# A change to a kernel

A Trainium2 kernel in Tile. Each change is traced through the code before it is run; then its result is given, and at the end why.

## The inputs

From the reference program:

~~~python
kernel_name = 'mk_adj_resnorm_d2_adj_256_4917a7'
_drawn_inputs = setup_inputs
def setup_inputs(seed: int = 0):
    np.random.seed(seed)
    _w = jnp.asarray
    def _rec_inputs():
        import jax
        import jax.numpy as jnp
        _gk = jax.random.key(seed)
        x = -0.0002928 + 1 * jax.random.normal(jax.random.fold_in(_gk, 1), (8, 2048, 256), jnp.float32)
        _a = jax.random.bernoulli(jax.random.fold_in(_gk, 2), 0.00390625, (2048, 2048))
        _a = jnp.logical_or(_a, jnp.swapaxes(_a, -1, -2))
        _a = jnp.logical_or(_a, jnp.eye(2048, dtype=bool))
        adj = _a.astype(jnp.int32)
        return x, adj
    x, adj = _rec_inputs()
    def _L0_gnn_setup():
        import jax, jax.numpy as jnp
        import numpy as np
        ALPHA = 0.2
        NEG_INF = -1000000000000.0
        key = jax.random.key(seed)
        k1, k2, k3, k4, k5 = jax.random.split(key, 5)
        B, N, C_in, C_out = (8, 2048, 256, 256)
        inp = jax.random.normal(k1, (B, N, C_in), dtype=jnp.float32)
        adj = jax.random.randint(k2, (N, N), 0, 2, dtype=jnp.int32)
        limit = 1.414 * np.sqrt(6.0 / (C_in + C_out))
        W1 = jax.random.uniform(k3, (C_in, C_out), jnp.float32, -limit, limit)
        W2 = jax.random.uniform(k4, (C_in, C_out), jnp.float32, -limit, limit)
        W3 = jax.random.uniform(k5, (C_in, C_out), jnp.float32, -limit, limit)
        return {'inp': inp, 'adj': adj, 'W1': W1, 'W2': W2, 'W3': W3}
    _L0_gnn_all = _L0_gnn_setup()
    _L0_gnn_in = {k: v for k, v in _L0_gnn_all.items() if k in ('W1', 'W2', 'W3', )}
    del _L0_gnn_all
    def _L1_gnn_setup():
        import jax, jax.numpy as jnp
        import numpy as np
        IN_DIM = 256
        OUT_DIM = 64
        NUM_HEADS = 4
        ALPHA = 0.2
        NEG_INF = -9000000000000000.0
        key = jax.random.key(seed)
        k1, k2, k3, k4 = jax.random.split(key, 4)
        B, N = (4, 2048)
        h = jax.random.normal(k1, (B, N, IN_DIM), dtype=jnp.float32)
        adj = jax.random.randint(k2, (N, N), 0, 2, dtype=jnp.int32)
        W = jax.random.normal(k3, (IN_DIM, NUM_HEADS * OUT_DIM), dtype=jnp.float32) * (1.0 / np.sqrt(IN_DIM))
        a = jax.random.normal(k4, (2 * OUT_DIM,), dtype=jnp.float32) * (1.0 / np.sqrt(2 * OUT_DIM))
        return {'h': h, 'adj': adj, 'W': W, 'a': a}
    _L1_gnn_all = _L1_gnn_setup()
    _L1_gnn_in = {k: v for k, v in _L1_gnn_all.items() if k in ('W', 'a', )}
    del _L1_gnn_all
    return {
        "x": x,
        "adj": adj,
        "L0_gnn_W1": _L0_gnn_in["W1"],
        "L0_gnn_W2": _L0_gnn_in["W2"],
        "L0_gnn_W3": _L0_gnn_in["W3"],
        "L1_gnn_W": _L1_gnn_in["W"],
        "L1_gnn_a": _L1_gnn_in["a"],
    }
def setup_inputs(seed=0):
    import zlib
    import numpy as np
    out = dict(_drawn_inputs(seed))
    spreads = {}
    factors = {}
    for name, (base, spread) in spreads.items():
        noise = np.random.default_rng([zlib.crc32(name.encode()), seed]).standard_normal(out[name].shape)
        drawn = base * np.exp(spread * noise) if base else spread * noise
        out[name] = jnp.asarray(drawn.astype(out[name].dtype))
    for name, factor in factors.items():
        out[name] = (out[name] * factor).astype(out[name].dtype)
    return out
~~~

## The kernel

This version passes the check below. Parts that the changes do not touch are left out, as marked.

~~~python
import math
from collections import deque
from contextlib import ExitStack
from functools import partial
from heapq import heappop, heappush
import concourse.bass as bass
import concourse.tile as tile
from concourse import mybir
from concourse.bass import ts
from concourse.masks import make_identity
from concourse._compat import with_exitstack
F32 = mybir.dt.float32
BF16 = mybir.dt.bfloat16
I32 = mybir.dt.int32
I16 = mybir.dt.int16
I8 = mybir.dt.int8
AF = mybir.ActivationFunctionType
ALU = mybir.AluOpType
AX = mybir.AxisListType
PSUM = bass.MemoryType.PSUM
AT = bass.IndirectOffsetOnAxis
P = 128
ALPHA = 0.2
EPS = 1e-5
H = 4
D = 64
MASKED = -127.0
DOWN = 2.0**-60
UP = 2.0**60
LOWEST = -3.0e38
SLOTS = (36, 24, 22, 21, 20, 19, 19, 18, 17, 17, 16, 15, 15, 14, 13, 12)
CHUNK = 2
RING = 16
SPLIT = 16
LEAD = 5
LATE = 6
SLACK = 9
AHEAD = 2
BLOCKS = 24
SHARE = 5
FAR = float(2**16)
class Weights:
    def __init__(self, nc, const, tmp, ps_tile, w1, w2, w3, wq, a, C, tag):
        KC = C // P
        self.ident = const.tile([P, P], F32, tag="ident", name=f"{tag}ident")
        make_identity(nc, self.ident)
        self.mhalf = const.tile([P, 1], F32, tag="mhalf", name=f"{tag}mhalf")
        nc.gpsimd.memset(self.mhalf, -0.5)
        self.roots = const.tile([P, 2], F32, tag="roots", name=f"{tag}roots")
        nc.gpsimd.memset(self.roots[:, 0:1], EPS)
        nc.gpsimd.memset(self.roots[:, 1:2], -math.log(2.0) / 3.0)
        self.w3 = const.tile([P, KC, C], F32, tag="w3", name=f"{tag}w3_sb")
        self.sqs = const.tile([P, KC, C + 3 * H], F32, tag="wqs", name=f"{tag}wqs")
        self.wqs = self.sqs[:, :, H:]
        self.A = const.tile([P, KC, C], F32, tag="A", name=f"{tag}A")
        a_bc = const.tile([P, 2 * D], F32, tag="a_bc", name=f"{tag}a_bc")
        w12 = tmp.tile([P, 2, KC, C], F32, tag="t", name=f"{tag}w12")
        for t, src in ((w12[:, 0], w1), (w12[:, 1], w2), (self.w3, w3)):
            nc.scalar.dma_start(t, src.rearrange("(k p) d -> p k d", p=P))
        nc.scalar.dma_start(self.wqs[:, :, :C], wq.rearrange("(k p) d -> p k d", p=P))
        nc.scalar.dma_start(a_bc, a.rearrange("(o d) -> o d", o=1).to_broadcast([P, 2 * D]))
        self.given = w12, a_bc
        self.of = nc, tmp, ps_tile, C, tag
    def products(self):
        nc, tmp, ps_tile, C, tag = self.of
        w12, a_bc = self.given
        KC = C // P
        wT = tmp.tile([P, 2, KC, C], F32, tag="t", name=f"{tag}wT")
        for i in range(2):
            pt = ps_tile(f"{tag}ps_w{i}")
            ptv = pt[:, : KC * C].rearrange("p (k d) -> p k d", k=KC)
            for kd in range(KC):
                for kc in range(KC):
# ... lines 74 to 88 left out
        for k in range(KC):
            for j in range(2):
                prod = tmp.tile([P, H, D], F32, tag="t", name=f"{tag}wa_{k}_{j}")
# ... lines 92 to 101 left out
    def rows_of(self, nc, const, j, C):
        self.wd = const.tile([P, C // P, P], F32, tag="wd", name="wd")
        nc.gpsimd.memset(self.wd, 0.0)
        for k in range(C // P):
            nc.vector.tensor_copy(
                self.wd[:, k, :].rearrange("p (h r) -> p h r", h=H)[:, :, 0],
                self.wqs[:, k, C + (1 - j) * H : C + (2 - j) * H],
            )
@with_exitstack
def fast_path(
    ctx: ExitStack,
    tc: tile.TileContext,
    x: bass.AP,
    adj: bass.AP,
    w1: bass.AP,
    w2: bass.AP,
    w3: bass.AP,
    wq: bass.AP,
    a: bass.AP,
    out: bass.AP,
    flag: bass.AP,
):
    nc = tc.nc
    B, N, C = x.shape
    NT = N // P
    KC = C // P
    HB = B // 2
    HC = HB * C
    MOST = 2 + max(SPLIT - 1, SLOTS[0] // 2)
    HG = HB * H
    HW = HC // 2
    CD = C + H
    QW = 2 * CD
    offs = [sum(SLOTS[:t]) for t in range(NT)]
    total = sum(SLOTS)
    const = ctx.enter_context(tc.tile_pool(name="const", bufs=1))
    ring = ctx.enter_context(tc.tile_pool(name="ring", bufs=RING))
    xop = ctx.enter_context(tc.tile_pool(name="xown", bufs=2))
    xrp = ctx.enter_context(tc.tile_pool(name="xres", bufs=3))
    gp = ctx.enter_context(tc.tile_pool(name="g", bufs=2))
    wp = ctx.enter_context(tc.tile_pool(name="wide", bufs=4))
    qp = ctx.enter_context(tc.tile_pool(name="q", bufs=1))
    hsp = ctx.enter_context(tc.tile_pool(name="hs", bufs=1))
    ep = ctx.enter_context(tc.tile_pool(name="e", bufs=3))
    dp = ctx.enter_context(tc.tile_pool(name="diag", bufs=4))
    sp = ctx.enter_context(tc.tile_pool(name="small", bufs=4))
    ps = ctx.enter_context(tc.tile_pool(name="ps", bufs=4, space=PSUM))
    psa = ctx.enter_context(tc.tile_pool(name="psa", bufs=4, space=PSUM))
    def ps_tile(name):
        return ps.tile([P, 512], F32, tag="ps", name=name)
    def acc_tile(name):
        return psa.tile([P, 512], F32, tag="acc", name=name)
    def ring_tile(name):
        return ring.tile([P, CHUNK * 2 * QW], F32, tag="ring", name=name)
    def wide_tile(name):
        return wp.tile([P, 2 * QW], F32, tag="t", name=name)
    def gather(dst, table, index):
        nc.gpsimd.indirect_dma_start(
            out=dst, out_offset=None, in_=table, in_offset=AT(ap=index, axis=0),
            bounds_check=table.shape[0] - 1, oob_is_err=False,
        )
    def scatter(group, table, index, src):
        nc.gpsimd.engine_nop()
        ins = nc.gpsimd.indirect_dma_start(
            out=table, out_offset=AT(ap=index, axis=0), in_=src, in_offset=None
        )
        tc.declare_no_dep(ins.ins, group=group, reason="no row is written twice")
        tc.add_to_no_dep_group(group, ins.ins)
    xg = [tc.dram_tile([N, HC], F32, name=f"xg_{h}") for h in range(2)]
    edges = tc.dram_tile([N, N], I16, name="edges")
    x1s = [tc.dram_tile([N, HC], F32, name=f"x1s_{h}") for h in range(2)]
    qg = [tc.dram_tile([N, 2 * QW], F32, name=f"qg_{h}") for h in range(2)]
    own_d = [tc.dram_tile([N, HG], F32, name=f"own_{h}") for h in range(2)]
# ... lines 175 to 179 left out
    ident = w.ident
    twice = const.tile([P, 64], F32, tag="twice", name="twice")
# ... lines 182 to 187 left out
    count = xrp.tile([P, N], I16, tag="xr", name="count")
    nc.gpsimd.iota(count, pattern=[[1, N]], base=1, channel_multiplier=0)
    ids = const.tile([P, NT], F32, tag="ids", name="ids")
# ... lines 191 to 193 left out
    meta = gp.tile([P, NT, 8], F32, tag="g", name="meta")
    nc.gpsimd.memset(meta, 0.0)
    ones = const.tile([P, P], F32, tag="ones", name="ones")
    nc.gpsimd.memset(ones, 1.0)
    deg = const.tile([P, NT], F32, tag="deg", name="deg")
    junk = hsp.tile([P, N], BF16, tag="hs", name="junk")
    def numbered(r):
        v = r.bitcast(I16)[:, :N]
        nc.vector.scalar_tensor_tensor(v, r[:, :N].bitcast(I32), 0.0, count, ALU.is_gt, ALU.mult)
        return v
# ... lines 204 to 211 left out
    key = const.tile([P, NT], F32, tag="key", name="key")
    nc.vector.scalar_tensor_tensor(key, deg, float(N), ids, ALU.mult, ALU.subtract)
    nkey = const.tile([P, NT], F32, tag="nkey", name="nkey")
# ... lines 215 to 227 left out
    rank = const.tile([P, NT], F32, tag="rank", name="rank")
    ranki = const.tile([P, NT], I32, tag="ranki", name="ranki")
    sign = const.tile([P, NT // 2], F32, tag="sign", name="sign")
# ... lines 231 to 253 left out
    ranked = const.tile([P, 2, NT], F32, tag="ranked", name="ranked")
    for i in range(2):
        pm = ps_tile(f"ps_meta_{i}")[:, :NT]
        nc.tensor.transpose(
            pm, metas.rearrange("t (p n) -> t n p", n=8)[:, i, :], ident[:NT, :NT]
        )
        nc.vector.tensor_copy(ranked[:, i, :], pm)
    order = const.tile([P, NT], I32, tag="order", name="order")
    nc.vector.tensor_copy(order, ranked[:, 0, :])
    degs = ranked[:, 1, :]
    orderR = const.tile([P, NT, 2], I32, tag="orderR", name="orderR")
    orderP = const.tile([P, NT, 2], I32, tag="orderP", name="orderP")
    half = const.tile([P, NT, 2], F32, tag="half", name="half")
    oidx = const.tile([P, 2, 2, NT, 2], I32, tag="oidx", name="oidx")
    idx = const.tile([P, total], I32, tag="idx", name="idx")
    neg = const.tile([P, total], F32, tag="neg", name="neg")
    nc.vector.tensor_scalar(
        half.rearrange("p t r -> p (t r)"),
        ids[:, 0:1].to_broadcast([P, 2 * NT]), 63.5, None, ALU.is_gt,
    )
    for r in range(2):
        rr = slice(64 * r, 64 * r + 64)
        pr = ps_tile(f"ps_half_{r}")[:, :NT]
        for c in range(2):
            nc.tensor.matmul(
                pr[64 * c : 64 * c + 64],
                lhsT=ident[rr, rr],
                rhs=ranked[rr, 0, :],
                start=True,
                stop=True,
                tile_position=(64 * r, 64 * c),
            )
        nc.vector.tensor_copy(orderR[:, :, r], pr)
    nc.vector.scalar_tensor_tensor(orderP, orderR, 2.0, half, ALU.mult, ALU.add)
    setup.__exit__(None, None, None)
    ctx.enter_context(tc.manual_schedule(engines={mybir.EngineType.Pool}))
    def checks():
        worst = wide_tile("worst")[:, :P]
        nc.gpsimd.memset(worst, 0.0)
        bad = const.tile([P, NT + 3], F32, tag="bad", name="bad")
        found, known = bad[:, NT + 1 : NT + 2], bad[:, NT + 2 : NT + 3]
        nc.vector.tensor_scalar(bad[:, :NT], degs, 0.5, None, ALU.is_lt)
        listless = wide_tile("listless")[:, :total]
        nc.vector.tensor_scalar(listless, neg, 0.0, 0.0, ALU.is_lt, ALU.add, accum_out=found)
        nc.vector.tensor_reduce(known, degs, AX.X, ALU.add)
        nc.vector.tensor_tensor(known, known, found, ALU.add)
        nc.vector.tensor_scalar(bad[:, NT : NT + 1], known, float(total), None, ALU.not_equal)
        nc.vector.tensor_reduce(worst[:, 0:1], bad[:, : NT + 1], AX.X, ALU.max)
        yield
        pb = ps_tile("ps_bad")
        nc.tensor.transpose(pb[:, :P], worst, ident)
        yield
        most = const.tile([P, 1], F32, tag="most", name="most")
        nc.vector.tensor_reduce(most[0:1, :], pb[0:1, :P], AX.X, ALU.max)
        nc.vector.tensor_copy(flag, most[0:1, :])
        yield
        nc.vector.scalar_tensor_tensor(half, half, 2.0 * N, orderR, ALU.mult, ALU.add)
        for h in range(2):
            for j in range(2):
                nc.vector.tensor_scalar(
                    oidx[:, h, j], half, float((h * HB + j) * N), None, ALU.add
                )
    up = list(range(NT))[::-1]
    def statistics(y, name):
        st = sp.tile([P, 2, nc.vector.BN_STATS_DIM], F32, tag="st", name=f"st_{name}")
        for i in range(2):
            nc.vector.bn_stats(st[:, i, :], y[:, 2 * i : 2 * i + 2, :].rearrange("p b c -> p c b"))
            yield
        mv = st.rearrange("p i (b s) -> p (i b) s", s=3)
        return mv[:, :, 1], mv[:, :, 2]
    def root(mv, name):
        _, var = mv
        z = sp.tile([P, HB], F32, tag="z", name=f"z_{name}", bufs=2)
        nc.scalar.activation(z, var, AF.Ln, bias=w.roots[:, 0:1], scale=1.0 / C)
        nc.scalar.activation(z, z, AF.Exp, bias=w.roots[:, 1:2], scale=-0.5)
        return z
    def factors(mv, z, name):
        mean, var = mv
        rstd = sp.tile([P, HB], F32, tag="rstd", name=f"rstd_{name}")
        nc.vector.scalar_tensor_tensor(rstd, z, 1.0 / C, z, ALU.mult, ALU.mult)
        nc.vector.scalar_tensor_tensor(rstd, var, EPS * C, rstd, ALU.add, ALU.mult)
        nc.vector.scalar_tensor_tensor(
            rstd, rstd, 3.0 * 2.0 ** (-2.0 / 3.0), z, ALU.subtract, ALU.mult, reverse0=True
        )
        nmr = sp.tile([P, HB], F32, tag="nmr", name=f"nmr_{name}")
        nc.vector.scalar_tensor_tensor(nmr, mean, -1.0, rstd, ALU.mult, ALU.mult)
        return rstd, nmr
    def normalise(dst, y, b, rstd, nmr):
        nc.scalar.activation(
            dst[:, b, :], y[:, b, :], AF.Identity,
            bias=nmr[:, b : b + 1], scale=rstd[:, b : b + 1],
        )
    def due(distance, stage, *args):
        heappush(events, (clock[0] + distance, len(stamps), partial(stage, *args)))
        stamps.append(None)
    def turn(src, name, i, dst):
        pt = ps_tile(f"ps_t_{name}_{i}")
        for j in range(4):
            nc.tensor.transpose(pt[:, ts(j, P)], src[:, ts(4 * i + j, P)], ident)
        due(2, nc.scalar.copy, dst[:, ts(i, 512)], pt)
    def project(srcT, weight, name, i, distance, evict):
        pp = ps_tile(f"ps_p_{name}_{i}")
        for j in range(2):
            for k in range(KC):
                nc.tensor.matmul(
                    pp[:, ts(j, C)],
                    lhsT=srcT[:, ts((2 * i + j) * KC + k, P)],
                    rhs=weight[:, k, :],
                    start=(k == 0),
                    stop=(k == KC - 1),
                )
        due(distance, evict, i, pp)
    class Unit:
        def __init__(self, layer, h, t):
            self.layer, self.h, self.t = layer, h, t
            self.K = SLOTS[t]
            self.name = f"{layer}_{h}_{t}"
            n = self.K
            if layer == 0 and n >= SPLIT:
                n = CHUNK * ((n + 2) // (2 * CHUNK))
            elif n > RING * CHUNK * 3 // 4:
                n = -(-n // 2)
            self.parts = [(0, n), (n, self.K - n)][: 1 if n == self.K else 2]
            self.chunks = [[] for _ in self.parts]
            self.p = [None] * len(self.parts)
            self.ps = [None] * len(self.parts)
            self.m, self.s, self.diags = [], [], []
            self.xo = None
            self.ready = False
    scored, tabled = [0], [0]
    late = deque()
    events, stamps = [], []
    clock = [0]
    credits = [RING]
    jobs = deque()
    def chunk_job(u, i, c):
        k0, K = u.parts[i]
        n = min(CHUNK, K - c * CHUNK)
        r = ring_tile(f"s_{u.name}_{i}_{c}")
        table = (xg, qg)[u.layer][u.h]
        rows = r[:, : CHUNK * table.shape[1]].rearrange("p (s w) -> p s w", s=CHUNK)
        for s in range(n):
            o = offs[u.t] + k0 + c * CHUNK + s
            gather(rows[:, s, :], table[:, :], idx[:, o : o + 1])
        u.chunks[i].append((rows, n, clock[0]))
    def pump():
        while jobs and credits[0] > 0 and jobs[0][0]():
            credits[0] -= 1
            jobs.popleft()[1]()
    listed = [False] * NT
    loaded = {}
    def list_job(t):
        r = ring_tile(f"nb_{t}")
        if t in up[:3]:
            gather(r[:, :N].bitcast(I32), adj, order[:, t : t + 1])
        else:
            gather(r.bitcast(I16)[:, :N], edges[:, :], order[:, t : t + 1])
        loaded[t] = r
    def neighbours(t):
        K, o = SLOTS[t], offs[t]
        while t not in loaded:
            yield
        at = clock[0] + 4
        while clock[0] < at:
            yield
        v = loaded[t].bitcast(I16)[:, :N]
# ... lines 420 to 422 left out
        some = sp.tile([P, 8 * BLOCKS], F32, tag="some", name=f"some_{t}", bufs=1)
# ... lines 424 to 429 left out
        m = sp.tile([P, 40], F32, tag="m", name=f"m_{t}", bufs=2)
# ... lines 431 to 436 left out
        far = sp.tile([P, 40], F32, tag="far", name=f"far_{t}", bufs=2)[:, :K]
# ... lines 438 to 440 left out
        )
        listed[t] = True
    def own_rows(u):
        u.xo = xop.tile([P, HC], F32, tag="xo", name=f"xo_{u.name}")
        gather(u.xo, xg[u.h][:, :], order[:, u.t : u.t + 1])
    def before0(u):
        if u.xo is None:
            own_rows(u)
        xo = u.xo
        u.xr = xrp.tile([P, 2, HW], F32, tag="xr", name=f"xr_{u.name}")
        for r in range(2):
            for c in range(2):
                nc.sync.dma_start(
                    u.xr[64 * c : 64 * c + 64, r, :], xo[64 * r : 64 * r + 64, ts(c, HW)]
                )
        for _ in range(4):
            yield
        xT = wide_tile(f"xT_{u.name}")
        for i in range(2):
            turn(xo, f"x_{u.name}", i, xT)
            yield
        for _ in range(3):
            yield
        while scored[0] < u.index - 1:
            yield
        u.g = gp.tile([P, HC], F32, tag="g", name=f"g_{u.name}")
        for i in range(2):
            project(
                xT, w.A, f"g_{u.name}", i, 2,
                lambda i, pp: nc.scalar.copy(u.g[:, ts(i, 512)], pp),
            )
            yield
        yield
        yield
        yield
        u.ready = True
    def logits0(u):
        while not u.ready:
            yield 0
        for i, (k0, K) in enumerate(u.parts):
            n, o = f"{u.name}_{i}", offs[u.t] + k0
            last = i == len(u.parts) - 1
            if i == 0:
                both = ep.tile([P, 2, HB, MOST], F32, tag="e", name=f"e_{n}")
            e = both[:, i, :, : 1 + K + 1]
            for k in range(K):
                c, s = divmod(k, CHUNK)
                while len(u.chunks[i]) <= c:
                    yield 0
                while clock[0] < u.chunks[i][c][2] + 3:
                    yield 0
                rows = u.chunks[i][c][0]
                for b in range(HB):
                    jt = sp.tile([P, C], BF16, tag="j", name=f"j_{n}_{k}_{b}", bufs=4)
                    nc.vector.tensor_tensor_reduce(
                        out=jt,
                        in0=rows[:, s, ts(b, C)],
                        in1=u.g[:, ts(b, C)],
                        scale=1.0,
                        scalar=0.0,
                        op0=ALU.mult,
                        op1=ALU.add,
                        accum_out=e[:, b, 1 + k : 2 + k],
                    )
                yield 1
            p = e[:, :, 1 : 1 + K]
            nc.vector.scalar_tensor_tensor(p, p, ALPHA, p, ALU.mult, ALU.max)
            nc.vector.tensor_tensor(
                p, p, neg[:, o : o + K].unsqueeze(1).to_broadcast([P, HB, K]), ALU.add
            )
            v = p
            if i:
                v = e[:, :, : 1 + K]
                nc.vector.tensor_copy(e[:, :, 0], u.m[0])
            m = sp.tile([P, HG], F32, tag="m1", name=f"m_{n}")[:, :HB]
            u.m.append(m)
            nc.vector.tensor_reduce(m, v, AX.X, ALU.max)
            nc.vector.tensor_tensor(
                v, v, m.unsqueeze(2).to_broadcast([P, HB, v.shape[2]]), ALU.subtract
            )
            due(2, nc.scalar.activation, v, v, AF.Exp)
            due(4, weights0, u, i, K, e, m)
            yield 0
    def weights0(u, i, K, e, m):
        p = v = e[:, :, 1 : 1 + K]
        sm = sp.tile([P, HG], F32, tag="s1", name=f"s_{u.name}_{i}")[:, :HB]
# ... lines 527 to 540 left out
    def spread_shares(u, e):
        fs = sp.tile([P, 2, 2], F32, tag="f0", name=f"f0_{u.name}", bufs=2)
# ... lines 543 to 556 left out
    def shares(u, G):
        f = sp.tile([P, 2, HG], F32, tag="f", name=f"f_{u.name}", bufs=1)[:, :, :G]
        top = sp.tile([P, HG], F32, tag="top", name=f"top_{u.name}", bufs=1)[:, :G]
# ... lines 560 to 568 left out
        fs = sp.tile([P, 2, 2, HG // 2], F32, tag="fs", name=f"fs_{u.name}", bufs=1)
# ... lines 570 to 603 left out
    def diagonals():
        for u in units[: 2 * NT]:
            for i, (k0, K) in enumerate(u.parts):
                while u.p[i] is None:
                    yield 0
                for k in range(K):
                    diag = dp.tile([P, HB, 64], F32, tag="dg", name=f"dg_{u.name}_{i}_{k}")
                    for b in range(HB):
                        nc.scalar.activation(
                            diag[:, b, :], twice, AF.Copy, scale=u.p[i][:, b, k : k + 1]
                        )
                    u.diags.append(diag)
                    yield 1
    def sums0(u):
        u.accs = []
        for i, (k0, K) in enumerate(u.parts):
            acc = None
            for k in range(K):
                while len(u.diags) <= k0 + k:
                    yield 0
                if acc is None:
                    acc = [acc_tile(f"acc_{u.name}_{i}_{r}") for r in range(2)]
                c, s = divmod(k, CHUNK)
# ... lines 627 to 630 left out
                if i == 1 and k == 4:
                    u.hs = hsp.tile([P, HC], F32, tag="hs", name=f"hs_{u.name}")
                    for r in range(2):
                        for j in range(2):
                            nc.scalar.activation(
                                u.hs[:, ts(2 * r + j, C)], u.accs[0][r][:, ts(j, C)], AF.Copy,
                                scale=u.fs[:, r, j : j + 1],
                            )
                yield 1
            u.accs.append(acc)
    def after0(u):
        h, t, n = u.h, u.t, u.name
        def whole():
            if len(u.parts) == 2:
                for r in range(2):
                    v = u.hs[:, ts(r, HW)]
                    nc.vector.tensor_tensor(v, v, u.accs[1][r], ALU.add)
            else:
                u.hs = hsp.tile([P, HC], F32, tag="hs", name=f"hs_{u.name}")
                for r in range(2):
                    nc.scalar.copy(u.hs[:, ts(r, HW)], u.accs[0][r])
        def turn_h(i):
            if i == 0:
                u.hT = wide_tile(f"hT_{n}")
            turn(u.hs, f"h_{n}", i, u.hT)
        def project_h(i):
            if i == 0:
                u.y = wide_tile(f"y0_{n}")[:, :HC]
                u.yb = u.y.rearrange("p (b c) -> p b c", b=HB)
                u.st = sp.tile([P, 2, nc.vector.BN_STATS_DIM], F32, tag="st", name=f"st_{n}")
            project(u.hT, w.w3, f"h_{n}", i, 3, residual)
        def residual(i, pp):
            nc.vector.scalar_tensor_tensor(
                u.y[:, ts(i, 512)], pp, 0.0, u.xr[:, i, :], ALU.max, ALU.add
            )
            nc.vector.bn_stats(
                u.st[:, i, :], u.yb[:, 2 * i : 2 * i + 2, :].rearrange("p b c -> p c b")
            )
            if i == 1:
                mv = u.st.rearrange("p i (b s) -> p (i b) s", s=3)
                u.mv = mv[:, :, 1], mv[:, :, 2]
                due(2, roots)
        def roots():
            u.z = root(u.mv, n)
            due(2, scales)
        def scales():
            u.scales = factors(u.mv, u.z, n)
            due(2, norms, 0)
            due(3, norms, 2)
        def norms(b0):
            for b in (b0, b0 + 1):
                normalise(u.yb, u.yb, b, *u.scales)
            if b0:
                nc.sync.dma_start(x1s[h][ts(t, P), :], u.y)
                due(2, turn_x, 0)
                due(3, turn_x, 1)
        def turn_x(i):
            if i == 0:
                u.x1T = wide_tile(f"x1T_{n}")
            turn(u.y, f"x1_{n}", i, u.x1T)
            due(4, queries, i)
        def queries(r):
            if r == 0:
                u.qrow = qp.tile([P, 2, QW + 2 * H], F32, tag="q", name=f"q_{n}")
            for j in range(2):
                i = 2 * r + j
                pq = ps_tile(f"ps_q_{n}_{i}")
                for k in range(KC):
                    nc.tensor.matmul(
                        pq[:, : C + 2 * H],
                        lhsT=u.x1T[:, ts(i * KC + k, P)],
                        rhs=w.sqs[:, k, j * H : j * H + CD + H],
                        start=(k == 0),
                        stop=(k == KC - 1),
                    )
                due(
                    2, nc.scalar.copy, u.qrow[:, r, ts(j, CD + H)], pq[:, : CD + H]
                )
            if r == 1:
                due(3, own_terms)
        def own_terms():
            for c in range(2):
                for j in range(2):
                    nc.sync.dma_start(
                        own_d[h][ts(t, P), ts(2 * c + j, H)].rearrange("(r p) g -> p r g", r=2),
                        u.qrow[64 * c : 64 * c + 64, :, j * (QW + H) : j * (QW + H) + H],
                    )
            late.append((clock[0] + 4, store))
        def store():
            for r in range(2):
                scatter(
                    f"q{h}",
                    qg[h].rearrange("n (q c) -> (n q) c", q=2),
                    orderP[:, t, r : r + 1],
                    u.qrow[:, r, H : H + QW],
                )
            tabled[0] += 1
        split = len(u.parts) == 2
        at = 4 if split else 2
        due(at, whole)
        for i in range(2):
            due(at + 2 + i, turn_h, i)
            due(at + 7 + i, project_h, i)
    def before1(u):
        h, t = u.h, u.t
        u.own = sp.tile([P, HG], F32, tag="own", name=f"own_{u.name}")
        nc.sync.dma_start(u.own, own_d[h][ts(t, P), :])
        u.ready = True
        yield
    def logits1(u):
        while not u.ready:
            yield 0
        for i, (k0, K) in enumerate(u.parts):
            n, o = f"{u.name}_{i}", offs[u.t] + k0
            wide = [P, K, HG]
            so = u.own.rearrange("p (b g) -> p b g", b=HB)
            e = ep.tile(wide, F32, tag="e", name=f"e_{n}")
            for c in range(-(-K // CHUNK)):
                while len(u.chunks[i]) <= c:
                    yield 0
                while clock[0] < u.chunks[i][c][2] + 5:
                    yield 0
                rows, ns, _ = u.chunks[i][c]
                nc.vector.tensor_tensor(
                    e[:, c * CHUNK : c * CHUNK + ns, :].rearrange("p s (b g) -> p s b g", b=HB),
                    rows[:, :ns, :].rearrange("p s (b w) -> p s b w", b=HB)[:, :, :, C:],
                    so.unsqueeze(1).to_broadcast([P, ns, HB, H]),
                    ALU.add,
                )
# ... lines 760 to 766 left out
            m = sp.tile([P, HG], F32, tag="m1", name=f"m1_{n}")
# ... lines 768 to 773 left out
            sm = sp.tile([P, HG], F32, tag="s1", name=f"s1_{n}")
# ... lines 775 to 788 left out
    def sums1(u):
        u.xr = xrp.tile([P, 2, HW], F32, tag="xr", name=f"xr_{u.name}")
# ... lines 791 to 826 left out
    def after1(u):
# ... lines 828 to 858 left out
        yb = y.rearrange("p (b c) -> p b c", b=HB)
        mv = yield from statistics(yb, n)
        def store(o):
            for r in range(2):
                for j in range(2):
                    scatter(
                        "out",
                        out.rearrange("b n c -> (b n) c"),
                        oidx[:, h, j, t, r : r + 1],
                        o[:, 2 * r + j, :],
                    )
        rstd, nmr = factors(mv, root(mv, n), n)
        o = wide_tile(f"o_{n}")[:, :HC].rearrange("p (b c) -> p b c", b=HB)
        yield
        for b in range(HB):
            normalise(o, yb, b, rstd, nmr)
            if b % 2 == 1:
                yield
        late.append((clock[0] + LATE, lambda: store(o)))
    units = [Unit(0, h, t) for h in range(2) for t in up]
    mixed = up[:8] + up[15:] + up[8:15]
    units += [Unit(1, 0, t) for t in mixed] + [Unit(1, 1, t) for t in mixed[::-1]]
    for j, u in enumerate(units):
        if j == 0:
            for t in up[:3]:
                jobs.append((lambda: True, lambda t=t: list_job(t)))
        elif j + 2 < NT:
            t = up[j + 2]
            jobs.append((lambda: True, lambda t=t: list_job(t)))
        for i, (k0, K) in enumerate(u.parts):
            for c in range(-(-K // CHUNK)):
                jobs.append(
                    (
                        lambda u=u: listed[u.t] and (u.layer == 0 or tabled[0] >= NT * (u.h + 1)),
                        lambda u=u, i=i, c=c: chunk_job(u, i, c),
                    )
                )
    for j, u in enumerate(units):
        u.index = j
    before = (before0, before1)
    logits = (logits0, logits1)
    sums = (sums0, sums1)
    ahead = [0.0]
    def all_logits():
        for u in units:
            yield from logits[u.layer](u)
            scored[0] += 1
    stream = all_logits()
    drawing, drawn = diagonals(), [0]
    queues = [deque() for _ in range(3)]
    starts, ends, lists = queues
    def tick(limit):
        pump()
        while late and late[0][0] <= clock[0]:
            late.popleft()[1]()
        while events and events[0][0] <= clock[0]:
            heappop(events)[2]()
        if drawn[0] < AHEAD:
            drawn[0] += next(drawing, 0)
        for _ in range(2):
            if ahead[0] < limit:
                ahead[0] += next(stream, 0)
        for queue in queues:
            for _ in range(min(len(queue), 2)):
                if queue and next(queue[0], queue) is queue:
                    queue.popleft()
        clock[0] += 1
    ordered = tc.manual_schedule(
        engines={mybir.EngineType.DVE, mybir.EngineType.Activation, mybir.EngineType.PE}
    )
    ordered.__enter__()
    for t in up[:3]:
        lists.append(neighbours(t))
    for u in units[:3]:
        starts.append(before[u.layer](u))
    for j, u in enumerate(units):
        begun = False
        if 0 < j and j + 2 < NT:
            lists.append(neighbours(up[j + 2]))
        if j == NT:
            ends.append(checks())
        if j == 2 * NT:
            ordered.__exit__(None, None, None)
        ends_of = [u.K - k0 - K for k0, K in u.parts]
        follow = [K for _, K in u.parts[1:]] + [units[min(j + 1, len(units) - 1)].parts[0][1]]
        while len(ends) > 1:
            tick(0)
        if 2 <= j < 10:
            b, i = divmod(j - 2, 2)
            n = ts(i, N // 2)
            nc.gpsimd.dma_start(xg[1][n, ts(b, C)], x[HB + b, n])
        if j + 3 < 2 * NT:
            own_rows(units[j + 3])
        left = float(u.K)
        for share in sums[u.layer](u):
            ahead[0] -= share
            drawn[0] -= share if u.layer == 0 else 0
            left -= share
            i = next(i for i, end in enumerate(ends_of) if left > end or end == 0)
            tick(follow[i] + (SLACK if u.layer == 0 else left - ends_of[i] + LEAD))
            if not begun and left <= u.K / 2 and j + 3 < len(units):
                begun = True
                v = units[j + 3]
                starts.append(before[v.layer](v))
        if u.layer == 0:
            after0(u)
        else:
            ends.append(after1(u))
    while any(queues) or late or events:
        tick(0)
@with_exitstack
def general_path(
    ctx: ExitStack,
    tc: tile.TileContext,
    x: bass.AP,
    adj: bass.AP,
    w1: bass.AP,
    w2: bass.AP,
    w3: bass.AP,
    wq: bass.AP,
    a: bass.AP,
    out: bass.AP,
):
    nc = tc.nc
    B, N, C = x.shape
    NT = N // P
    KC = C // P
    NCH = N // 512
    const = ctx.enter_context(tc.tile_pool(name="gconst", bufs=1))
    maskp = ctx.enter_context(tc.tile_pool(name="gmask", bufs=1))
    xp = ctx.enter_context(tc.tile_pool(name="gxrow", bufs=NT))
    widep = ctx.enter_context(tc.tile_pool(name="gwide", bufs=2 * H))
    valp = ctx.enter_context(tc.tile_pool(name="gval", bufs=1))
    tp = ctx.enter_context(tc.tile_pool(name="gt", bufs=4))
    ptp = ctx.enter_context(tc.tile_pool(name="gpT", bufs=2))
    ep = ctx.enter_context(tc.tile_pool(name="gepi", bufs=2))
    sp = ctx.enter_context(tc.tile_pool(name="gsmall", bufs=8))
    ps = ctx.enter_context(tc.tile_pool(name="gps", bufs=3, space=PSUM))
    psa = ctx.enter_context(tc.tile_pool(name="gpsa", bufs=2, space=PSUM))
    def ps_tile(name):
        return ps.tile([P, 1024], F32, tag="ps", name=name)
    def wide_tile(name):
        return widep.tile([P, N], F32, tag="wide", name=name)
# ... lines 1002 to 1004 left out
    ident = w.ident
    mask = maskp.tile([P, NT, N], I8, tag="mask", name="gmask")
    for it in range(NT):
        t = tp.tile([P, N], I32, tag="t", name=f"gadj_{it}")
        nc.scalar.dma_start(t, adj[ts(it, P), :])
        nc.vector.tensor_scalar(mask[:, it, :], t, 0.0, MASKED, ALU.is_le, ALU.mult)
    def batch(b):
        xrows = []
        for it in range(NT):
            t = xp.tile([P, C], F32, tag="x", name=f"gx_{it}")
            nc.sync.dma_start(t, x[b, ts(it, P), :])
            xrows.append(t)
        def transpose_rows(dst, name):
            for g in range(NT // 4):
                pt = ps_tile(f"gps_x_{name}_{g}").rearrange("p (k n) -> p k n", k=KC)
                for j in range(4):
                    for k in range(KC):
                        nc.tensor.transpose(
                            pt[:, k, ts(j, P)], xrows[4 * g + j][:, ts(k, P)], ident
                        )
                nc.vector.tensor_copy(dst[0][:, ts(g, 512)], pt[:, 0, :])
                nc.scalar.copy(dst[1][:, ts(g, 512)], pt[:, 1, :])
        def transpose_p(t, name):
            pT = ptp.tile([P, NT, P], F32, tag="pT", name=f"gpT_{name}")
            for half in range(2):
                pt = ps_tile(f"gps_t_{name}_{half}").rearrange("p (j n) -> p j n", n=P)
                for j in range(8):
                    nc.tensor.transpose(pt[:, j, :], t[:, ts(half * 8 + j, P)], ident)
                nc.scalar.copy(pT[:, ts(half, 8), :], pt)
            return pT
        def masked_max(t, it, name):
            mx = sp.tile([P, 1], F32, tag="mx", name=f"gmx_{name}")
# ... lines 1037 to 1046 left out
            nm = sp.tile([P, 1], F32, tag="nm", name=f"gnm_{name}")
            nc.vector.tensor_scalar_mul(nm, mx, -1.0)
            return nm
        def layernorm(y, dst, name):
            st = sp.tile([P, nc.vector.BN_STATS_DIM], F32, tag="st", name=f"gst_{name}")
            nc.vector.bn_stats(st, y)
            mv = sp.tile([P, nc.vector.BN_AGGR_DIM], F32, tag="mv", name=f"gmv_{name}")
            nc.vector.bn_aggr(mv, st)
            rstd = sp.tile([P, 1], F32, tag="rstd", name=f"grstd_{name}")
            nc.gpsimd.tensor_scalar_add(rstd, mv[:, 1:2], EPS)
            nc.gpsimd.tensor_tensor(rstd, rstd, w.mhalf, ALU.pow)
            nc.vector.tensor_scalar(dst, y, mv[:, 0:1], rstd, ALU.subtract, ALU.mult)
        xT = [wide_tile(f"gxT_{k}") for k in range(KC)]
# ... lines 1060 to 1074 left out
        h3 = valp.tile([P, NT, C], F32, tag="val", name="gh3")
# ... lines 1076 to 1087 left out
        for it in range(NT):
            t = tp.tile([P, N], F32, tag="t", name=f"gt0_{it}")
# ... lines 1090 to 1103 left out
            sm = sp.tile([P, 1], F32, tag="sm0", name=f"gsm0_{it}")
            nc.scalar.activation(t, t, AF.Exp, bias=nm, accum_out=sm)
            pT = transpose_p(t, f"0_{it}")
            acc = psa.tile([P, 512], F32, tag="acc", name=f"gacc0_{it}")[:, :C]
# ... lines 1108 to 1111 left out
            rs = sp.tile([P, 1], F32, tag="rs0", name=f"grs0_{it}")
            nc.vector.reciprocal(rs, sm)
            u = ep.tile([P, C], F32, tag="u", name=f"gu0_{it}")
            nc.scalar.activation(u, acc, AF.Relu, scale=rs)
            y = ep.tile([P, C], F32, tag="y", name=f"gy0_{it}")
            nc.vector.tensor_tensor(y, u, xrows[it], ALU.add)
            layernorm(y, xrows[it], f"0_{it}")
        xT = [wide_tile(f"gx1T_{k}") for k in range(KC)]
        transpose_rows(xT, "1")
        dT = tp.tile([P, N], F32, tag="t", name="gdT")
# ... lines 1122 to 1133 left out
        q = valp.tile([P, NT, C], F32, tag="val", name="gq")
        s = sp.tile([P, NT, H], F32, tag="s", name="gs", bufs=1)
# ... lines 1136 to 1156 left out
        for it in range(NT):
            sm = sp.tile([P, H], F32, tag="sm1", name=f"gsm1_{it}")
            acc = psa.tile([P, 512], F32, tag="acc", name=f"gacc1_{it}")[:, :C]
            for h in range(H):
                t = tp.tile([P, N], F32, tag="t", name=f"gt1_{it}_{h}")
# ... lines 1162 to 1175 left out
            rs = sp.tile([P, H], F32, tag="rs1", name=f"grs1_{it}")
            nc.vector.reciprocal(rs, sm)
            u = ep.tile([P, C], F32, tag="u", name=f"gu1_{it}")
# ... lines 1179 to 1184 left out
            n = ep.tile([P, C], F32, tag="n", name=f"gn_{it}")
            nc.vector.tensor_scalar_min(n, u, 0.0)
            nc.scalar.activation(n, n, AF.Exp)
            y = ep.tile([P, C], F32, tag="y", name=f"gy1_{it}")
# ... lines 1189 to 1206 left out
):
    nc = tc.nc
    flagp = ctx.enter_context(tc.tile_pool(name="flag", bufs=1))
    flag = flagp.tile([1, 1], I32, tag="flag", name="flag")
# ... lines 1211 to 1216 left out
_INS = ["x", "adj", "L0_gnn_W1", "L0_gnn_W2", "L0_gnn_W3", "L1_gnn_W", "L1_gnn_a"]
def kernel(**inputs):
# ... lines 1219 to 1225 left out
    for name in _INS:
        v = _np.ascontiguousarray(inputs[name])
        arrays[f"in_{name}_dram"] = v
        args.append(
            nc.dram_tensor(
# ... lines 1231 to 1234 left out
    args.append(nc.dram_tensor("out_0_dram", shape, F32, kind="ExternalOutput").ap())
# ... lines 1236 to 1240 left out
~~~

## The check

Each version is built for the chip and then run in the instruction-level simulator with its race detector on. The run must end, and the outputs must be finite and agree with the reference within bounds. A version can fail by a data race, a semaphore race, a deadlock, NaN or inf, wrong values, a read of memory that it has not written, or a refusal by the build. The simulator fills memory that was never written with NaN and refuses most reads of bytes that still belong to an earlier tile. Tile gives a tile its slot at its first write; tiles of one tag take their slots in the order in which the code first writes them, while other ready work may be reordered; a deadlock over slots is found when the kernel is built. The race detector takes semaphore waits and drains, with what follows from them, as order. Queue order serves between TensorE's matmuls and transposes, except in the row-tile case below; on another engine it does not order a compute instruction's write after an earlier compute instruction's read, whatever the distance. It also counts as data races, when nothing orders them, two engines on one PSUM bank and 32-partition quadrant, reads included; two matmuls from different row tiles of one tiling mode into one bank and quadrant; and two Pool instructions in which different Q7 cores both read or both write the same 16 partitions, the cores being counted from each operand's start partition. A wait on an engine's compute instruction covers its earlier compute instructions. Most reads of SBUF or PSUM bytes last written under another tensor's name are refused, padding included.

## Change 1, to the kernel above

~~~diff
--- before.py
+++ after.py
@@ -31,7 +31,7 @@
 SLOTS = (36, 24, 22, 21, 20, 19, 19, 18, 17, 17, 16, 15, 15, 14, 13, 12)
 CHUNK = 2
 RING = 16
-SPLIT = 16
+SPLIT = 19
 LEAD = 5
 LATE = 6
 SLACK = 9
@@ -136,8 +136,8 @@
     total = sum(SLOTS)
     const = ctx.enter_context(tc.tile_pool(name="const", bufs=1))
     ring = ctx.enter_context(tc.tile_pool(name="ring", bufs=RING))
-    xop = ctx.enter_context(tc.tile_pool(name="xown", bufs=2))
-    xrp = ctx.enter_context(tc.tile_pool(name="xres", bufs=3))
+    xop = ctx.enter_context(tc.tile_pool(name="xown", bufs=1))
+    xrp = ctx.enter_context(tc.tile_pool(name="xres", bufs=4))
     gp = ctx.enter_context(tc.tile_pool(name="g", bufs=2))
     wp = ctx.enter_context(tc.tile_pool(name="wide", bufs=4))
     qp = ctx.enter_context(tc.tile_pool(name="q", bufs=1))
@@ -289,7 +289,7 @@
     ctx.enter_context(tc.manual_schedule(engines={mybir.EngineType.Pool}))
     def checks():
         worst = wide_tile("worst")[:, :P]
-        nc.gpsimd.memset(worst, 0.0)
+        nc.vector.memset(worst, 0.0)
         bad = const.tile([P, NT + 3], F32, tag="bad", name="bad")
         found, known = bad[:, NT + 1 : NT + 2], bad[:, NT + 2 : NT + 3]
         nc.vector.tensor_scalar(bad[:, :NT], degs, 0.5, None, ALU.is_lt)
@@ -346,23 +346,25 @@
     def due(distance, stage, *args):
         heappush(events, (clock[0] + distance, len(stamps), partial(stage, *args)))
         stamps.append(None)
-    def turn(src, name, i, dst):
-        pt = ps_tile(f"ps_t_{name}_{i}")
-        for j in range(4):
-            nc.tensor.transpose(pt[:, ts(j, P)], src[:, ts(4 * i + j, P)], ident)
-        due(2, nc.scalar.copy, dst[:, ts(i, 512)], pt)
-    def project(srcT, weight, name, i, distance, evict):
-        pp = ps_tile(f"ps_p_{name}_{i}")
-        for j in range(2):
-            for k in range(KC):
-                nc.tensor.matmul(
-                    pp[:, ts(j, C)],
-                    lhsT=srcT[:, ts((2 * i + j) * KC + k, P)],
-                    rhs=weight[:, k, :],
-                    start=(k == 0),
-                    stop=(k == KC - 1),
-                )
-        due(distance, evict, i, pp)
+    def turn(src, name, dst):
+        for i in range(2):
+            pt = ps_tile(f"ps_t_{name}_{i}")
+            for j in range(4):
+                nc.tensor.transpose(pt[:, ts(j, P)], src[:, ts(4 * i + j, P)], ident)
+            due(2, nc.scalar.copy, dst[:, ts(i, 512)], pt)
+    def project(srcT, weight, name, distance, evict):
+        for i in range(2):
+            pp = ps_tile(f"ps_p_{name}_{i}")
+            for j in range(2):
+                for k in range(KC):
+                    nc.tensor.matmul(
+                        pp[:, ts(j, C)],
+                        lhsT=srcT[:, ts((2 * i + j) * KC + k, P)],
+                        rhs=weight[:, k, :],
+                        start=(k == 0),
+                        stop=(k == KC - 1),
+                    )
+            due(distance + i, evict, i, pp)
     class Unit:
         def __init__(self, layer, h, t):
             self.layer, self.h, self.t = layer, h, t
@@ -456,23 +458,17 @@
         for _ in range(4):
             yield
         xT = wide_tile(f"xT_{u.name}")
-        for i in range(2):
-            turn(xo, f"x_{u.name}", i, xT)
-            yield
-        for _ in range(3):
+        turn(xo, f"x_{u.name}", xT)
+        for _ in range(4):
             yield
         while scored[0] < u.index - 1:
             yield
         u.g = gp.tile([P, HC], F32, tag="g", name=f"g_{u.name}")
-        for i in range(2):
-            project(
-                xT, w.A, f"g_{u.name}", i, 2,
-                lambda i, pp: nc.scalar.copy(u.g[:, ts(i, 512)], pp),
-            )
+        project(
+            xT, w.A, f"g_{u.name}", 2, lambda i, pp: nc.scalar.copy(u.g[:, ts(i, 512)], pp)
+        )
+        for _ in range(5):
             yield
-        yield
-        yield
-        yield
         u.ready = True
     def logits0(u):
         while not u.ready:
@@ -649,16 +645,14 @@
                 u.hs = hsp.tile([P, HC], F32, tag="hs", name=f"hs_{u.name}")
                 for r in range(2):
                     nc.scalar.copy(u.hs[:, ts(r, HW)], u.accs[0][r])
-        def turn_h(i):
-            if i == 0:
-                u.hT = wide_tile(f"hT_{n}")
-            turn(u.hs, f"h_{n}", i, u.hT)
-        def project_h(i):
-            if i == 0:
-                u.y = wide_tile(f"y0_{n}")[:, :HC]
-                u.yb = u.y.rearrange("p (b c) -> p b c", b=HB)
-                u.st = sp.tile([P, 2, nc.vector.BN_STATS_DIM], F32, tag="st", name=f"st_{n}")
-            project(u.hT, w.w3, f"h_{n}", i, 3, residual)
+        def turn_h():
+            u.hT = wide_tile(f"hT_{n}")
+            turn(u.hs, f"h_{n}", u.hT)
+        def project_h():
+            u.y = wide_tile(f"y0_{n}")[:, :HC]
+            u.yb = u.y.rearrange("p (b c) -> p b c", b=HB)
+            u.st = sp.tile([P, 2, nc.vector.BN_STATS_DIM], F32, tag="st", name=f"st_{n}")
+            project(u.hT, w.w3, f"h_{n}", 3, residual)
         def residual(i, pp):
             nc.vector.scalar_tensor_tensor(
                 u.y[:, ts(i, 512)], pp, 0.0, u.xr[:, i, :], ALU.max, ALU.add
@@ -682,13 +676,12 @@
                 normalise(u.yb, u.yb, b, *u.scales)
             if b0:
                 nc.sync.dma_start(x1s[h][ts(t, P), :], u.y)
-                due(2, turn_x, 0)
-                due(3, turn_x, 1)
-        def turn_x(i):
-            if i == 0:
-                u.x1T = wide_tile(f"x1T_{n}")
-            turn(u.y, f"x1_{n}", i, u.x1T)
-            due(4, queries, i)
+                due(2, turn_x)
+        def turn_x():
+            u.x1T = wide_tile(f"x1T_{n}")
+            turn(u.y, f"x1_{n}", u.x1T)
+            due(4, queries, 0)
+            due(6, queries, 1)
         def queries(r):
             if r == 0:
                 u.qrow = qp.tile([P, 2, QW + 2 * H], F32, tag="q", name=f"q_{n}")
@@ -715,7 +708,7 @@
                         own_d[h][ts(t, P), ts(2 * c + j, H)].rearrange("(r p) g -> p r g", r=2),
                         u.qrow[64 * c : 64 * c + 64, :, j * (QW + H) : j * (QW + H) + H],
                     )
-            late.append((clock[0] + 4, store))
+            late.append((clock[0] + 1, store))
         def store():
             for r in range(2):
                 scatter(
@@ -728,9 +721,8 @@
         split = len(u.parts) == 2
         at = 4 if split else 2
         due(at, whole)
-        for i in range(2):
-            due(at + 2 + i, turn_h, i)
-            due(at + 7 + i, project_h, i)
+        due(at + 2, turn_h)
+        due(at + 6, project_h)
     def before1(u):
         h, t = u.h, u.t
         u.own = sp.tile([P, HG], F32, tag="own", name=f"own_{u.name}")
@@ -948,7 +940,7 @@
             n = ts(i, N // 2)
             nc.gpsimd.dma_start(xg[1][n, ts(b, C)], x[HB + b, n])
         if j + 3 < 2 * NT:
-            own_rows(units[j + 3])
+            due(2, own_rows, units[j + 3])
         left = float(u.K)
         for share in sums[u.layer](u):
             ahead[0] -= share
~~~

### Trace

1. The hunks, in order.
   - `SPLIT = 19`: changes `MOST`, `Unit.parts` for layer 0, and the width of the `e` tile.
   - `xop` bufs 2 to 1 (tag `xo`) and `xrp` bufs 3 to 4 (tag `xr`): SBUF slots.
   - `checks`: the memset of `worst` moves from Pool to DVE.
   - `turn` and `project` now loop over both halves at once, taking two `ps` banks per call, with evictions at 2 and 2, or at `distance + i`.
   - `before0`: one `turn`, four yields, one `project`, five yields.
   - `turn_h`, `project_h`, `turn_x`, `queries`: new event distances on tags `t`, `ps` and `q`.
   - `store` of the q rows goes late at `clock + 1` instead of `+ 4`.
   - `own_rows(units[j + 3])` becomes `due(2, own_rows, units[j + 3])`: Pool gather into tag `xo`.

2. `SPLIT`. `MOST` was 2 + max(15, 18) = 20 and is now 2 + max(18, 18) = 20. Units with K = 18, 17, 17 and 16 become single-part. The slice `1 + K + 1` is 20 for K = 18, which fits `MOST`. K = 19 still splits: 2 * (21 // 4) = 10 and 9. An 18-row unit takes nine ring tiles of 16. The inside of `weights0` and `sums0` is partly left out, but the printed `after0` branches on `len(u.parts)`, so a single part copies `accs[0]`. No fault appears here.

3. Space. `xo` is [128, 1024] F32, or 4096 B per partition. `xr` is [128, 2, 512] F32, also 4096 B, and `count` with 2048 I16 is 4096 B too. One slot less and one slot more give a net of 0 bytes.

4. `worst`. DVE writes [128, 128] F32 in SBUF, which is legal, and the later `tensor_reduce` writes column 0 of the same tile. DVE order is manual and Tile tracks the overlap. The transpose reads `worst` after both under the same name. Closed.

5. Are the evictions emitted before their readers? In `before0`, suppose two generator steps run per tick. If `turn` is issued first in tick c, y1 and y2 fall in c, y3 and y4 in c+1, and `project` comes in the queue phase of c+2, after the events of c+2 have emitted both copies. For `u.g`, `project` at c schedules copies at c+2 and c+3. Five yields end with `u.ready` in the queue phase of c+2 at the earliest, so `logits0` first uses it in tick c+3, after that tick's events. Closed by `while events and events[0][0] <= clock[0]` standing before the stream loop.

6. `after0`. `turn_h` at `at + 2` has its copies at `at + 4`, and `project_h` is at `at + 6`. `turn_x` has copies two ticks later and `queries` at 4 and 6. `queries(1)` evicts at +2 and `own_terms` follows at +3, so `qrow` is written first. The `store` at +1 still follows in code, and Tile orders its read of `qrow`. These emission orders close. Paired `ps` tiles put more pressure on the four banks; this is not counted out, since any harm would be a slot cycle of the same kind as the next question.

7. The `xo` slot. Can the single slot be claimed by a tile whose readers sit behind a tile still waiting for it? The lines are:
   - `u.xo = xop.tile([P, HC], F32, tag="xo", ...)` then `gather(u.xo, ...)` on Pool, whose order is manual.
   - readers: four `nc.sync.dma_start` into `u.xr`, and the PE transposes of `turn(xo, ...)`; PE order is manual from `ordered.__enter__()`.
   - `for u in units[:3]: starts.append(before[u.layer](u))`, where units 0, 1, 2 have `u.xo is None` and gather inside `before0`.
   - at j = 0, `due(2, own_rows, units[3])` with clock 0, so the event is at 2.

8. First trips, with `starts` holding three generators and two steps per tick on `queue[0]`.
   - Tick 0: the first step of `before0(0)` gathers `xo_0` and issues its DMAs, then yields; the second step yields.
   - Tick 1: yields three and four.
   - Tick 2: events come before queues, so `own_rows(units[3])` issues the gather of `xo_3`. Then the queue phase runs `turn` for unit 0.
   - `before0(0)` has 4 + 4 + 5 yields, so it leaves the head several ticks later. Only then does `before0(1)` run, finding `u.xo is None` and gathering `xo_1`.
   The first writes of tag `xo` are therefore 0, 3, 1, 2.

9. Following the slot. `xo_0` takes the only slot. `xo_3` waits for the transposes of `xo_0`; these need only `xo_0`, `ident` and `ps`, so this wait can end. `xo_3` then owns the slot until its readers are done. Those readers are in `before0(3)`, which is appended to `starts` at the middle of unit 0, behind generators 1 and 2; the head-only loop advances 1 and 2 to their end first. So on PE, the transposes `ps_t_x_…` of unit 1 stand ahead of those of unit 3.

10. The cycle. The gather of `xo_1` needs the slot of `xo_3`. That slot is freed only after unit 3's transposes. PE must run unit 1's transposes before those, and unit 1's transposes need the data of `xo_1`. Pool cannot pass the gather either, as its order is manual. Could the order of PE be relaxed? `ordered` covers DVE, Activation and PE until `j == 2 * NT`, which is 32, far after unit 3. Could another slot serve? `bufs=1`, none.

11. Was the earlier arrangement different here? With two slots, `own_rows(units[3])` ran before any tick, so `xo_3` held one slot while `xo_0`, `xo_1`, `xo_2` passed through the other in turn. The change removes that second slot, and a two-tick delay does not put the gather of unit 3 behind those of units 1 and 2.

12. A middle trip for completeness: at j = 5, `own_rows(units[8])` follows by two ticks, while `before0(7)` was started in the middle of unit 4. It may or may not have been transposed by then; the first cycle is met earlier and settles the matter.

13. Weighing. The q-row and `project` timings close, the `SPLIT` widths fit, and space is unchanged. The slot cycle between `xo_3` and `xo_1` follows from emission order alone and holds on every schedule that keeps the manual PE and Pool order. It should be found when the kernel is built, as a deadlock over slots.

Verdict before the run: it deadlocks (chance of passing: 3 in 100).

### Result

The version deadlocked.

~~~text
DeadlockException: Deadlock detected!
Tile xo_0_0_14_567 (needed by I-570, InstDMACopy from kernel.py::159) is waiting for a slot of tag 'xo' of pool 'xown' (bufs=1); all of that tag's slots are held by xo_0_0_12_455.
If the tiles on a line above must be live at the same time, raise bufs= for their tag or give some of them another tag.
  line 1228, in kernel: with _tile.TileContext(nc) as tc:
~~~

## Trying a fix

Steps 8 to 10 found it: `xo_0_0_12`, the tile of `units[3]`, holds the one `xown` slot while I-570 gathers `xo_0_0_14`, of `units[1]`. A repair can gate the early gather on the transposes of the unit before it, keeping `bufs=1`; otherwise `before0` gathers.

~~~diff
--- before.py
+++ after.py
@@ -383,4 +383,5 @@
             self.xo = None
             self.ready = False
+            self.turned = False
     scored, tabled = [0], [0]
     late = deque()
@@ -460,4 +461,5 @@
         xT = wide_tile(f"xT_{u.name}")
         turn(xo, f"x_{u.name}", xT)
+        u.turned = True
         for _ in range(4):
             yield
@@ -941,5 +943,5 @@
             nc.gpsimd.dma_start(xg[1][n, ts(b, C)], x[HB + b, n])
         if j + 3 < 2 * NT:
-            due(2, own_rows, units[j + 3])
+            due(2, lambda p, v: p.turned and own_rows(v), units[j + 2], units[j + 3])
         left = float(u.K)
         for share in sums[u.layer](u):
~~~

The generators in `starts` run one after another, so every `xo` is now first written after the readers of the one before it are emitted; `units[3]` gathers inside `before0`. Space stays unchanged. The early gather also waits for the `xr` copies of the unit before, whose slot comes free with an older `residual`; at 12 or more ticks a unit that seems early enough. A hidden cycle over the paired `ps` tiles remains the main risk. Chance of passing: 77 in 100.

The patched version passed the check.

The build ends and the simulation passes; the patched version was not run on a chip. The patch cures the fault: an early gather is issued only when its predecessor's readers already stand in the code, otherwise `before0` issues it. It gives up the early gather of `units[3]`, and of any later unit whose predecessor has not turned by then; how many those are was not shown. `bufs=1` stays.

## Why change 1 failed

Tiles of one tag take slots in the order of their first writes in the code, as the check text says. With one slot, each tile's readers must therefore be able to finish before the next gather, on PE and Pool in their fixed order. The older kernel called `own_rows(units[j + 3])` even earlier; its second `xo` slot let the first three units pass.

On a chip. The build stops while the instructions are being ordered, so no program exists and nothing reaches a chip.

The trace in hindsight. Steps 8 to 10 decided it and hold. Step 1 is wrong where it says that `SPLIT = 19` changes `MOST` and the width of the `e` tile, while step 2's own count leaves `MOST`, and so that width, as they were; nothing later rests on it. Recounted: 18 + 2 fills `MOST`; 19 splits into 10 and 9; `xo`, `xr` and `count` are 4096 B each; `before0` has 13 yields for unit 0. Step 9 leaves out the four `nc.sync.dma_start` readers when it frees `xo_0`, which changes nothing. Step 6 left the paired `ps` tiles uncounted; the failing build does not settle them, but the patched version keeps them and passes. Step 2 leaned in part on left-out lines, and the pass bears it out. Step 12 was left open; in the patched version the test of `p.turned` makes either answer safe for the slot.

To carry over. When a change cuts a tag to one slot or delays an allocation, list that tag's first writes in code order and check that each tile's readers come, on every manually ordered engine, before any instruction that needs the tile that takes its slot.
